# A change to a kernel

A Trainium2 kernel in raw Bass. Each change is traced through the code before it is run; then its result is given, and at the end why.

## The inputs

The reference program's inputs, by name, type and shape:

~~~text
L0_attn_a_x: float32 [8, 512, 128]
L0_attn_a_Wq: float32 [128, 128]
L0_attn_a_Wk: float32 [128, 128]
L0_attn_a_Wv: float32 [128, 128]
L0_attn_a_Wo: float32 [128, 128]
L0_attn_b_W_attn: float32 [384, 128]
L0_attn_b_W_out: float32 [128, 128]
L0_ffn_Ws: float32 [128, 8]
L0_ffn_bs: float32 [8]
L0_ffn_Wg: float32 [8, 128, 344]
L0_ffn_Wu: float32 [8, 128, 344]
L0_ffn_Wd: float32 [8, 344, 128]
L1_attn_a_Wk: float32 [128, 1024]
L1_attn_a_Wv: float32 [128, 1024]
L1_attn_a_Wq: float32 [128, 1024]
L1_attn_a_Wbeta: float32 [128, 16]
L1_attn_a_Wout: float32 [1024, 128]
L1_attn_b_Wq: float32 [128, 128]
L1_attn_b_Wk: float32 [128, 128]
L1_attn_b_Wv: float32 [128, 128]
L1_attn_b_Wp: float32 [128, 128]
L1_attn_b_bp: float32 [128]
L1_attn_b_rel_embed: float32 [256, 128]
L1_ffn_gate_w: float32 [8, 128]
L1_ffn_down_w: float32 [8, 64, 128]
L1_ffn_down_b: float32 [8, 64]
L1_ffn_up_w: float32 [8, 128, 64]
L1_ffn_up_b: float32 [8, 128]
~~~

## The kernel

This version passes the check below. Parts that the changes do not touch are left out, as marked.

~~~python
from contextlib import ExitStack
import concourse.bass as bass
from concourse import mybir
F32 = mybir.dt.float32
BF16 = mybir.dt.bfloat16
ACT = mybir.ActivationFunctionType
ALU = mybir.AluOpType
AX = mybir.AxisListType
P = 128
T = 512
NT = T // P
H = 16
HD = P // H
DM = 64
NC2 = H * DM // P
E = 8
# ... lines 17 to 21 left out
KROWS = SLOTS * HD
G4 = 4
NG = H // G4
BLOCKS = [(0, 0), (0, 1), (0, 2), (0, 3), (1, 1), (1, 2), (1, 3), (3, 3), (2, 2), (2, 3)]
SLOT = {b: n for n, b in enumerate(BLOCKS)}
COLS = len(BLOCKS) * P
JOBS = [[0], [1, 3], [2]]
JOB_AT = [0, 512, 1024]
JOB_N = [512, 512, 256]
LAYERS = ["attn_a", "moe_1", "attn_b", "moe_2", "lin_attn", "adapter_1", "rel_attn", "adapter_2"]
def build(nc, a_x, a_wq, a_wk, a_wv, a_wo, b_wattn, b_wout, m_ws, m_bs, m_wg, m_wu, m_wd,
# ... lines 33 to 40 left out
    assert (a_x.shape[1], a_x.shape[2]) == (T, P) and r_rel.shape[0] == 2 * P and 2 * BN == P
    with ExitStack() as ctx:
        def sb(name, shape, dt=F32):
            return ctx.enter_context(nc.sbuf_tensor(name, shape, dt))
        def sem(name):
            return ctx.enter_context(nc.semaphore(name))
        ident = sb("ident", [P, P])
# ... lines 48 to 52 left out
        half = sb("half", [P, 2])
        spread_q = sb("spread_q", [P, 3, H // 2, 2, 8, HD], BF16)
        spread_k = sb("spread_k", [P, 3, H // 2, 2, 8, HD], BF16)
        pick_max = sb("pick_max", [P, G4, P], BF16)
        head_of = sb("head_of", [P, H])
        pair_of = sb("pair_of", [P, 2])
        before = sb("before", [P, E, E])
# ... lines 60 to 66 stand in the diff
        wg = sb("wg", [P, E, F])
        wu = sb("wu", [P, E, F])
        wd = sb("wd", [P, E, NF, P])
        wk_l = sb("wk_l", [P, H * DM])
        wv_l = sb("wv_l", [P, H * DM])
        wq_l = sb("wq_l", [P, H * DM])
        wbeta = sb("wbeta", [P, H])
        wout_l = sb("wout_l", [P, NC2, P])
        gateT = sb("gateT", [P, E])
# ... lines 76 to 84 left out
        xnT = sb("xnT", [P, T])
        values = sb("values", [P, NT, H, HD + 1])
        neg_maxT = sb("neg_maxT", [P, 2, T], BF16)
        WORK = 29900
        work = sb("work", [P, WORK])
        def part(at, shape, dt=F32):
            n = 1
            for d in shape:
                n *= d
            words = n if dt == F32 else (n + 1) // 2
            assert at + words <= WORK, (at + words, WORK)
            ap = work[:, at:at + words]
            if dt != F32:
                ap = ap.bitcast(dt)
            if len(shape) > 1:
                names = "abcd"[:len(shape)]
                ap = ap.rearrange("p (" + " ".join(names) + ") -> p " + " ".join(names),
                                  **dict(zip(names[1:], shape[1:])))
            return ap, at + words
        NSTAGE = 3 + 1 + 4 + 2 + KD + KD
        stage, at = part(0, [NSTAGE, P])
        stage_gate, at = part(at, [P])
        q_st, at = part(0, [H // 2, T], BF16)
# ... lines 108 to 125 stand in the diff
        hidden, at = part(at, [2, NF, T])
        lg, at = part(at, [NT, E])
        gt, at = part(at, [NT, E, E])
        eq, at = part(at, [NT, E, E])
        rank, at = part(at, [NT, E])
        top, at = part(at, [NT])
        lgd, at = part(at, [NT, E])
        ex, at = part(at, [NT, E])
        mix, at = part(at, [NT, E])
        tot, at = part(at, [NT])
        l_qT, at = part(0, [NC2, T])
        l_kT, at = part(at, [NC2, T])
        l_k, at = part(at, [NT, H * DM])
        l_v, at = part(at, [NT, H * DM])
        l_vk, at = part(at, [NT, H * DM])
        l_sq, at = part(at, [2, T])
        l_wt, at = part(at, [2, NT, P])
        l_st, at = part(at, [2, NT - 1, P])
        l_tmp, at = part(at, [2, NT, P])
        l_beta, at = part(at, [NT, H])
        l_inv, at = part(at, [2, NT, H])
        pooled, at = part(0, [1])
        pool_rep, at = part(at, [P])
        d_hid, at = part(at, [KD, T])
        d_up, at = part(at, [KD, P])
        d_lg, at = part(at, [E])
        d_negm, at = part(at, [1])
        d_ex, at = part(at, [E])
        d_z, at = part(at, [1])
        d_p, at = part(at, [E])
        d_gt, at = part(at, [E, E])
        d_eq, at = part(at, [E, E])
        d_rank, at = part(at, [E])
        d_w, at = part(at, [E])
        d_s, at = part(at, [1])
        d_w4, at = part(at, [KD])
        d_wT, at = part(at, [P])
        psum = ctx.enter_context(nc.psum_tensor("banks", [P, 8, 512], F32))
        def bank(n):
            return psum[:, n, :]
        loaded = sem("loaded")
        const = sem("constants")
        zeroed = sem("zeroed")
        stage_T = sem("stage_transposed")
        weights = sem("weights_ready")
        started = sem("turn_started")
        x_in = sem("x_loaded")
        step = sem("vector_step")
        x_done = sem("layer_done")
        normed = sem("norm_stats")
        rstd_ok = sem("norm_rstd")
        pool_step = sem("pool_step")
        xn_ok = sem("norm_rows")
# ... lines 179 to 181 left out
        a_hi = sem("attn_part_hi")
        a_res = sem("attn_part_rest")
        a_mid = sem("attn_part_mid")
        a_lo = sem("attn_part_lo")
# ... lines 186 to 188 left out
        a_kst = sem("attn_k_stacked")
        a_s1 = sem("attn_scores_rows")
        a_max = sem("attn_row_max")
        a_mparts = sem("attn_max_parts")
        a_maxT = sem("attn_max_transposed")
        a_mrow = sem("attn_max_rows")
# ... lines 195 to 200 stand in the diff
        a_y = sem("attn_out_projected")
        r_shift = sem("rel_q_shifted")
        r_qm = sem("rel_q_masked")
        r_rel_ok = sem("rel_products")
        r_even = sem("rel_even_blocks")
        r_odd = sem("rel_odd_blocks")
# ... lines 207 to 285 left out
        ] + [(wd[0:n, :, j, :], m_wd[:, f0:f0 + n, :].rearrange("e f d -> f e d")) for j, (f0, n) in enumerate(FT)]
        LOADED = 16 * len(loads)
        @block.sync
        def _(sp):
            with nc.allow_non_contiguous_dma(reason="biases by partition"):
                for dst, src in loads:
                    sp.dma_start(dst, src).then_inc(loaded, 16)
# ... lines 293 to 300 left out
        def pool_norm(eng, n):
            eng.wait_ge(normed, 8 * n + 8)
            eng.tensor_scalar(rstd[:, :], moments[:, :, 1], EPS, None, ALU.add).then_inc(pool_step, 1)
            eng.wait_ge(pool_step, n + 1)
            eng.tensor_tensor(rstd[:, :], rstd[:, :], half[:, 1:2].to_broadcast([P, NT]),
                              ALU.pow).then_inc(rstd_ok, 1)
# ... lines 307 to 316 stand in the diff
                                      pattern=[[0, H], [1, IC]], channel_multiplier=-1).then_inc(r_diag, 1)
        def pool_lin(eng):
            eng.wait_ge(xnT_ok, 5)
            eng.memset(l_st[:, :, :, :], 0.0).then_inc(l_zero, 1)
            eng.wait_ge(l_ssc, 1)
            eng.tensor_tensor(l_inv[:, :, :, :], l_inv[:, :, :, :],
                              half[:, 0:1].unsqueeze(2).unsqueeze(3).to_broadcast([P, 2, NT, H]),
                              ALU.pow).then_inc(l_norm, 1)
            eng.wait_ge(l_bok, 1)
            for c in range(NC2 + 2):
                if c < NC2:
                    eng.wait_ge(l_vks, c + 1)
                    v = l_v[:, :, P * c:P * c + P].rearrange("p t (r d) -> p t r d", r=2)
                    eng.tensor_tensor(v, v, l_beta[:, :, 2 * c:2 * c + 2].unsqueeze(3)
                                      .to_broadcast([P, NT, 2, DM]), ALU.mult).then_inc(l_bv, 1)
# ... lines 332 to 337 left out
        def _(eng):
            zeros = [ident, identb, mask_qk, mask_kq, spread_q, spread_k, pick_max, neg_maxT]
            for z in zeros:
                eng.memset(z[...], 0.0).then_inc(zeroed, 1)
            for o in (keep_ge, head_of, pair_of, before, ones):
# ... lines 343 to 345 left out
            eng.memset(values[:, :, :, HD:HD + 1], 1.0).then_inc(zeroed, 1)
            eng.wait_ge(zeroed, len(zeros) + 8)
            for m in (ident, identb):
# ... lines 349 to 359 left out
            for spread, of_slot in ((spread_q, Q_PART), (spread_k, K_PART)):
                for slot, x_part in enumerate(of_slot):
                    v = spread[:, x_part, :, :, slot, :]
                    eng.affine_select(out=v, in_=v, compare_op=ALU.not_equal, fill=1.0, base=0,
                                      pattern=[[-16, H // 2], [-8, 2], [-1, HD]],
                                      channel_multiplier=1).then_inc(const, 1)
                    n_const += 1
            for p3 in range(3):
                eng.wait_ge(const, n_const)
                eng.affine_select(out=pick_max[:, :, :], in_=pick_max[:, :, :], compare_op=ALU.not_equal,
                                  fill=1.0, base=-G4 * p3, pattern=[[-1, G4], [0, P]],
                                  channel_multiplier=1).then_inc(const, 1)
                n_const += 1
            for tab, n, width in ((head_of, H, HD), (pair_of, 2, DM)):
# ... lines 374 to 380 left out
            assert n_const == CONSTS
# ... lines 382 to 393 left out
                pool_rel(eng)
                pool_norm(eng, 7)
                eng.nop().then_inc(ended, 1)
                eng.wait_ge(started, b + 1)
        def act_norm(eng, n):
            eng.wait_ge(xn_T, n + 1)
# ... lines 400 to 411 stand in the diff
                eng.wait_ge(a_maxT, NG * n + G + 1)
                if G >= 2:
                    eng.wait_ge(a_s2, 3 * (H * n + G4 * (G - 1)))
                eng.activation(neg_maxT[0:3 * G4, G % 2, :], bank(6 + G % 2)[0:3 * G4, 0:T // 2].bitcast(BF16),
                               ACT.Copy).then_inc(a_mrow, 1)
            max_rows(0)
            for h in range(H):
                if h >= 2:
                    eng.wait_ge(a_pv, H * n + h - 1)
                for j in range(3):
# ... lines 422 to 429 stand in the diff
            eng.wait_ge(m_lgd, n + 1)
            eng.activation(ex[:, :, :], lgd[:, :, :], ACT.Exp).then_inc(m_ex, 1)
            for i in range(E * NF):
                w = FT[i % NF][1]
                eng.wait_ge(m_g, E * NF * n + i + 1)
                if i >= 2:
                    eng.wait_ge(m_h, E * NF * n + i - 1)
                eng.activation(silu[0:w, i % 2, :], bank(i % 2)[0:w, :], ACT.Silu).then_inc(m_silu, 1)
        def act_lin(eng):
            eng.wait_ge(l_bz, 1)
            eng.activation(l_beta[:, :, :], bank(6)[:, 0:NT * H].rearrange("p (t h) -> p t h", t=NT),
                           ACT.Exp, scale=-1.0).then_inc(l_be, 1)
            for i in range(2 * NC2):
                dst = (l_qT, l_kT)[i % 2][:, i // 2, :]
                eng.wait_ge(l_pq, i + 1)
                eng.activation(dst, bank(i % 2), ACT.Copy).then_inc(l_qk, 1)
# ... lines 446 to 449 left out
            def columns(c):
                eng.wait_ge(l_oT, c + 1)
                eng.activation(l_kT[:, c, :], bank(6 + c % 2), ACT.Copy).then_inc(l_oTs, 1)
            for c in range(NC2):
# ... lines 454 to 458 left out
                for r in range(2):
                    own = slice(DM * r, DM * r + DM)
                    i = eng.activation(l_st[own, c % 2, :, own],
                                       bank(2 + c % 2)[own, 0:(NT - 1) * P].rearrange("p (u d) -> p u d", d=P)[:, :, own],
                                       ACT.Copy)
# ... lines 464 to 468 left out
        def act_adapter(eng, n):
# ... lines 470 to 476 left out
            eng.activation(d_wT[0:E, :], bank(5)[0:E, 0:P], ACT.Copy).then_inc(d_wTs, 1)
        def act_rel(eng):
            act_parts(eng, 2, float(HD) ** -0.5)
            for i in range(P // 8):
                eng.wait_ge(r_rel_ok, 2 * i + 2)
                v = bank((2 * i + 1) % 4).rearrange("p (i t h) -> p h t i", i=8, t=NT)
                eng.activation(sc[:, :, 1:10:4, 8 * i:8 * i + 8], v[:, :, 1:4, :], ACT.Copy)
                eng.activation(sc[:, :, 3, 8 * i:8 * i + 8], v[:, :, 3, :], ACT.Copy).then_inc(r_odd, 1)
            def exps(h):
# ... lines 486 to 488 left out
                for n, (t, bk, col) in enumerate(ROW_JOBS):
                    eng.wait_ge(r_max, 4 * h + (3 if n == 1 else n + 1))
                    eng.activation(r_prob[:, h % 2, at[t]:at[t] + (t + 1) * P],
                                   bank(bk)[:, col:col + (t + 1) * P], ACT.Exp,
                                   bias=r_neg_max[:, h % 2, t:t + 1]).then_inc(r_p, 1)
            def columns(h):
                for j in range(2):
                    eng.wait_ge(r_pT, 3 * h + j + 1)
                    if h >= 2:
                        eng.wait_ge(a_pv, 2 * H + h - 1)
                    eng.activation(r_probT[:, h % 2, JOB_AT[j]:JOB_AT[j] + JOB_N[j]],
                                   bank(5 + (3 * h + j) % 2)[:, 0:JOB_N[j]], ACT.Copy).then_inc(r_pTa, 1)
            for i in range(1, H + 2):
                if i <= H:
# ... lines 503 to 508 stand in the diff
        def _(eng):
            eng.wait_ge(weights, 6)
            with eng.Fori(0, B) as b:
                act_norm(eng, 0)
                act_attn(eng, 0, float(HD) ** -0.5)
                act_norm(eng, 1)
# ... lines 515 to 529 left out
        def pe_norm(eng, n):
            for t in range(NT):
                eng.wait_ge(xn_ok, 4 * n + t + 1)
                m = eng.transpose(bank(7)[:, P * t:P * t + P], xn[:, t, :], ident[:, :])
            m.then_inc(xn_T, 1)
        def pe_stack(eng, n, w):
            eng.wait_ge(xnT_ok, (0, 2, 6)[n] + 1)
            eng.matmul(bank(0), w[:, 0, :], xnT[:, :], start=True, stop=True).then_inc(a_proj, 1)
            eng.matmul(bank(1), w[:, 1, :], xnT[:, :], start=True, stop=True).then_inc(a_proj, 1)
            for t in range(NT):
                m = eng.matmul(bank(2)[:, P * t:P * t + P], xnT[:, P * t:P * t + P], w[:, 2, :],
                               start=True, stop=True)
            m.then_inc(a_proj, 1)
            for i in range(H):
                g, w2 = i // 2, i % 2
                if g == 0:
                    eng.wait_ge(a_hi, 2 * n + w2 + 1)
                    eng.wait_ge(a_mid, 2 * n + w2 + 1)
                    eng.wait_ge(a_lo, 2 * n + w2 + 1)
                if i >= 4:
# ... lines 550 to 558 stand in the diff
                m = eng.transpose(bank(0)[:, P * t:P * t + P], xn[:, t, :], ident[:, :])
            m.then_inc(a_oT, 1)
            eng.wait_ge(a_oTs, n + 1)
            for t in range(NT):
                m = eng.matmul(bank(1)[:, P * t:P * t + P], xnT[:, P * t:P * t + P], w[:, 3, :],
                               start=True, stop=bias is None)
                if bias is not None:
                    m = eng.matmul(bank(1)[:, P * t:P * t + P], ones[0:1, 0:P], bias, start=False, stop=True)
            m.then_inc(a_y, 1)
        def rows_of(G):
            return ([[(hh, 3, 0)] for hh in range(G4)] + [[(hh, 2, 0)] for hh in range(G4)] +
                    [[(r, t, 0), (r + 2, t, (t + 1) * P)] for t in (1, 0) for r in range(2)])
        NROW = len(rows_of(0))
# ... lines 572 to 574 left out
        def pe_attn(eng, n, w):
            pe_stack(eng, n, w)
            def score_rows(G, jobs):
                for i in jobs:
                    k = NROW * G + i
                    if k == 2:
                        eng.wait_ge(a_v, n + 1)
                    if k >= 3:
                        eng.wait_ge(a_max, NROW * NG * n + k - 2)
                    for hh, t, col in rows_of(G)[i]:
                        h, N = G4 * G + hh, (t + 1) * P
# ... lines 586 to 592 left out
            def max_columns(G):
                eng.wait_ge(a_mparts, NG * n + G + 1)
                if G >= 2:
                    eng.wait_ge(a_o, NG * n + G - 1)
                for t in range(NT):
                    m = eng.transpose(bank(6 + G % 2)[0:3 * G4, P // 2 * t:P // 2 * (t + 1)].bitcast(BF16),
                                      max_part[:, G % 2, t, 0:3 * G4], identb[:, :])
                m.then_inc(a_maxT, 1)
            def score_columns(h):
                G, hh = h // G4, h % G4
                if hh == 0:
                    eng.wait_ge(a_mrow, NG * n + G + 1)
                for j in range(3):
# ... lines 606 to 608 left out
                    for s in JOBS[j]:
                        N = T - P * s
                        eng.matmul(bank(3 + j)[:, col:col + N], stacked(k_st, h, slice(P * s, P * s + P)),
                                   stacked(q_st, h, slice(P * s, T)), start=True, stop=False)
                        eng.matmul(bank(3 + j)[:, col:col + P], identb[:, :], mask_kq[:, :],
                                   start=False, stop=False)
                        m = eng.matmul(bank(3 + j)[:, col:col + N], pick_max[:, hh, :],
                                       neg_maxT[:, G % 2, P * s:T], start=False, stop=True)
                        col += N
                    m.then_inc(a_s2, 1)
# ... lines 619 to 631 stand in the diff
            for h in range(H):
                G = h // G4
                score_columns(h)
                if G < NG - 1:
# ... lines 636 to 644 stand in the diff
            for t in range(NT):
                eng.matmul(bank(6)[:, E * t:E * t + E], xnT[:, P * t:P * t + P], ws[:, :], start=True, stop=False)
                m = eng.matmul(bank(6)[:, E * t:E * t + E], ones[0:1, 0:P], bs_row[:, :], start=False, stop=True)
            m.then_inc(m_logit, 1)
            def down(e):
                eng.wait_ge(m_h, NF * (E * n + e + 1))
                if e >= 2:
                    eng.wait_ge(m_acc, E * n + e - 1)
                for t in range(NT):
                    for j, (_, w) in enumerate(FT):
# ... lines 655 to 658 left out
            for e in range(E):
                for j, (f0, w) in enumerate(FT):
# ... lines 661 to 663 left out
                    eng.matmul(bank(i % 2)[0:w, :], wg[:, e, f0:f0 + w], xnT[:, :],
# ... lines 665 to 667 left out
                    eng.matmul(bank(2 + i % 2)[0:w, :], wu[:, e, f0:f0 + w], xnT[:, :],
# ... lines 669 to 672 left out
        def pe_lin(eng):
            eng.wait_ge(xnT_ok, 5)
            for t in range(NT):
                m = eng.matmul(bank(6)[:, H * t:H * t + H], xnT[:, P * t:P * t + P], wbeta[:, :],
# ... lines 677 to 685 left out
            for i in range(2 * NC2):
                if i >= 2:
                    eng.wait_ge(l_qk, i - 1)
                eng.matmul(bank(i % 2), (wq_l, wk_l)[i % 2][:, P * (i // 2):P * (i // 2) + P], xnT[:, :],
# ... lines 690 to 693 left out
                eng.matmul(bank(2 + i % 2), xnT[:, P * t:P * t + P],
# ... lines 695 to 737 left out
            def transposes(c):
# ... lines 739 to 741 left out
                for t in range(NT):
                    m = eng.transpose(bank(6 + c % 2)[:, P * t:P * t + P], l_v[:, t, P * c:P * c + P], ident[:, :])
# ... lines 744 to 758 left out
        def pe_adapter(eng, n):
            eng.wait_ge(xnT_ok, (6, 8)[n])
            for k in range(KD):
                eng.matmul(bank(k), downT[:, k, :], xnT[:, :], start=True, stop=True).then_inc(d_dn, 1)
            eng.wait_ge(d_pool, n + 1)
            eng.matmul(bank(6)[:, 0:E], pool_rep[:, :], gateT[:, :], start=True, stop=True).then_inc(d_gate_ok, 1)
            eng.wait_ge(d_ws, n + 1)
            eng.transpose(bank(5)[0:E, 0:P], d_w[:, :], ident[:, :]).then_inc(d_wTp, 1)
# ... lines 767 to 769 left out
            for t in range(NT):
                o = bank(4)[:, P * t:P * t + P]
                for k in range(KD):
                    eng.matmul(o, d_hid[:, k, P * t:P * t + P], d_up[:, k, :], start=(k == 0), stop=False)
                m = eng.matmul(o, d_wT[0:E, :], up_b[:, :], start=False, stop=True)
            m.then_inc(d_y, 1)
# ... lines 776 to 793 stand in the diff
                    k = 3 * h + j
                    if k >= 2:
                        eng.wait_ge(r_sum, k - 1)
                    else:
                        eng.wait_ge(r_even, P // 8)
                        eng.wait_ge(r_odd, P // 8)
                        eng.wait_ge(a_kst, 3 * H // 2)
                    col = 0
                    for s in JOBS[j]:
                        N = T - P * s
                        eng.matmul(bank(k % 2)[:, col:col + N], stacked(k_st, h, slice(P * s, P * s + P)),
                                   stacked(q_st, h, slice(P * s, T)), start=True, stop=False)
# ... lines 806 to 809 left out
            def rows(h):
                eng.wait_ge(r_sum, 3 * (h + 1))
                for i, (t, bk, col) in enumerate(ROW_JOBS):
                    if h >= 1 and i != 2:
                        eng.wait_ge(r_p, 4 * (h - 1) + (1, 3, 3, 4)[i])
                    for s in range(t + 1):
                        m = eng.transpose(bank(bk)[:, col + P * s:col + P * s + P], sc[:, h, SLOT[(s, t)], :],
                                          ident[:, :])
                    if i != 1:
                        m.then_inc(r_sT, 1)
            def columns(h):
                at = {0: 0, 1: P, 2: 3 * P, 3: 6 * P}
                eng.wait_ge(r_p, 4 * (h + 1))
                for j in range(3):
# ... lines 824 to 830 left out
                    first = JOB_AT[j] // P
                    for b in range(first, first + JOB_N[j] // P):
                        s, t = BLOCKS[b]
                        m = eng.transpose(bank(5 + k % 2)[:, P * (b - first):P * (b - first) + P],
                                          r_prob[:, h % 2, at[t] + P * s:at[t] + P * s + P], ident[:, :])
                    m.then_inc(r_pT, 1)
            def weigh(h):
                G, hh = h // G4, h % G4
                eng.wait_ge(r_pTa, 2 * h + 2)
# ... lines 840 to 852 stand in the diff
                if 1 <= i <= H:
# ... lines 854 to 861 stand in the diff
            eng.wait_ge(loaded, LOADED)
            eng.wait_ge(const, CONSTS)
            for n in range(NSTAGE):
                m = eng.transpose(bank(n // 4)[:, P * (n % 4):P * (n % 4) + P], stage[:, n, :], ident[:, :])
                if n % 4 == 3 or n == NSTAGE - 1:
                    m.then_inc(stage_T, 1)
            eng.transpose(bank(6)[:, 0:E], stage_gate[0:E, :], ident[0:E, 0:E]).then_inc(stage_T, 1)
            eng.wait_ge(weights, 6)
# ... lines 870 to 889 left out
        def _(eng):
            steps = [0]
            def link(ins):
                steps[0] += 1
                ins.then_inc(step, 1)
                eng.wait_ge(step, steps[0])
            def flat(n):
                return bank(n).rearrange("p (t d) -> p t d", t=NT)
            def norm(n):
# ... lines 899 to 908 left out
                for t in range(NT):
                    eng.tensor_scalar(xn[:, t, :], x[:, t, :], moments[:, t, 0:1], rstd[:, t:t + 1],
                                      ALU.subtract, ALU.mult).then_inc(xn_ok, 1)
            def add_to_x(bk):
                eng.tensor_tensor(x[:, :, :], x[:, :, :], flat(bk), ALU.add).then_inc(x_done, 1)
            def parts_of_qk(n, scale):
# ... lines 915 to 939 stand in the diff
                    o[:, :, :, 0:HD], inv[:, G % 2, :, :].unsqueeze(3).to_broadcast([P, NT, G4, HD]),
                    ALU.mult).then_inc(a_o, 1)
            def attn(n, scale):
                parts_of_qk(n, scale)
                def row_max(G, jobs):
                    for i in jobs:
                        k = NROW * (NG * n + G) + i
                        eng.wait_ge(a_s1, k + 1)
                        job = rows_of(G)[i]
                        hh, t, _ = job[0]
                        src = bank((NROW * G + i) % 3)[:, 0:len(job) * (t + 1) * P]
                        src = src.rearrange("p (h k) -> p h k", h=len(job))
                        hs = slice(hh, hh + 2 * len(job) - 1, 2)
                        eng.tensor_reduce(neg_max[:, G % 2, t, hs], src, AX.X, ALU.max,
                                          negate=True).then_inc(a_max, 1)
                def split_max(G):
                    b = G % 2
                    eng.wait_ge(a_max, NROW * (NG * n + G + 1))
                    hi, mid, lo = (max_part[:, b, :, G4 * p:G4 * p + G4] for p in range(3))
                    link(eng.tensor_copy(hi, neg_max[:, b, :, :]))
                    link(eng.tensor_tensor(max_res[:, b, :, :], neg_max[:, b, :, :], hi, ALU.subtract))
                    link(eng.tensor_copy(mid, max_res[:, b, :, :]))
                    eng.tensor_tensor(lo, max_res[:, b, :, :], mid, ALU.subtract).then_inc(a_mparts, 1)
                row_max(0, range(NROW))
# ... lines 964 to 974 stand in the diff
                add_to_x(1)
            def moe(n):
                eng.wait_ge(m_logit, n + 1)
                link(eng.tensor_copy(lg[:, :, :], bank(6)[:, 0:NT * E].rearrange("p (t e) -> p t e", t=NT)))
                link(eng.tensor_reduce(top[:, :], lg[:, :, :], AX.X, ALU.max))
                eng.tensor_tensor(lgd[:, :, :], lg[:, :, :], top[:, :].unsqueeze(2).to_broadcast([P, NT, E]),
                                  ALU.subtract).then_inc(m_lgd, 1)
                mine = lg[:, :, :].unsqueeze(3).to_broadcast([P, NT, E, E])
                other = lg[:, :, :].unsqueeze(2).to_broadcast([P, NT, E, E])
                link(eng.tensor_tensor(eq[:, :, :, :], other, mine, ALU.is_equal))
                link(eng.tensor_tensor(eq[:, :, :, :], eq[:, :, :, :],
                                       before[:, :, :].unsqueeze(1).to_broadcast([P, NT, E, E]), ALU.mult))
                link(eng.tensor_tensor(gt[:, :, :, :], other, mine, ALU.is_gt))
                link(eng.tensor_tensor(gt[:, :, :, :], gt[:, :, :, :], eq[:, :, :, :], ALU.add))
                link(eng.tensor_reduce(rank[:, :, :], gt[:, :, :, :], AX.X, ALU.add))
                eng.wait_ge(m_ex, n + 1)
                link(eng.scalar_tensor_tensor(out=mix[:, :, :], in0=rank[:, :, :], scalar=2.0, in1=ex[:, :, :],
                                              op0=ALU.is_lt, op1=ALU.mult))
                link(eng.tensor_reduce(tot[:, :], mix[:, :, :], AX.X, ALU.add))
                link(eng.reciprocal(tot[:, :], tot[:, :]))
                eng.tensor_tensor(mix[:, :, :], mix[:, :, :], tot[:, :].unsqueeze(2).to_broadcast([P, NT, E]),
                                  ALU.mult).then_inc(m_mix, 1)
                def add(e):
# ... lines 998 to 1002 left out
                    for t in range(NT):
                        i = eng.scalar_tensor_tensor(out=x[:, t, :], in0=bank(4 + e % 2)[:, P * t:P * t + P],
                                                     scalar=mix[:, t, e:e + 1], in1=x[:, t, :],
                                                     op0=ALU.mult, op1=ALU.add)
# ... lines 1007 to 1010 left out
                for e in range(E):
                    for j, (_, w) in enumerate(FT):
# ... lines 1013 to 1017 left out
                        eng.tensor_tensor(hidden[0:w, e % 2, j, :], silu[0:w, i % 2, :], bank(2 + i % 2)[0:w, :],
                                          ALU.mult).then_inc(m_h, 1)
# ... lines 1020 to 1022 left out
            def lin():
                eng.wait_ge(l_be, 1)
                link(eng.tensor_scalar(l_beta[:, :, :], l_beta[:, :, :], 1.0, None, ALU.add))
# ... lines 1026 to 1035 left out
                link(eng.tensor_scalar(l_inv[:, :, :, :], l_inv[:, :, :, :], 1e-12, None, ALU.max))
                link(eng.reciprocal(l_inv[:, :, :, :], l_inv[:, :, :, :]))
                link(eng.tensor_scalar(l_inv[:, 0, :, :], l_inv[:, 0, :, :], float(DM) ** -0.5, None, ALU.mult))
                eng.wait_ge(l_kv, 2 * NC2)
                def scale_values(c):
                    src = l_v[:, :, P * c:P * c + P].rearrange("p t (r d) -> p t r d", r=2)
                    dst = l_vk[:, :, P * c:P * c + P].rearrange("p t (r d) -> p t r d", r=2)
                    eng.tensor_tensor(dst, src,
                                      l_inv[:, 1, :, 2 * c:2 * c + 2].unsqueeze(3).to_broadcast([P, NT, 2, DM]),
                                      ALU.mult).then_inc(l_vks, 1)
                def mask_scores(c):
                    for r in range(2):
# ... lines 1048 to 1051 left out
                        eng.tensor_tensor(l_wt[:, r, :, :], flat(r),
                                          keep_ge[:, :].unsqueeze(1).to_broadcast([P, NT, P]),
                                          ALU.mult).then_inc(l_wts, 1)
                def scale_out(c):
# ... lines 1056 to 1060 left out
                    eng.tensor_tensor(dst, o,
                                      l_inv[:, 0, :, 2 * c:2 * c + 2].unsqueeze(3).to_broadcast([P, NT, 2, DM]),
                                      ALU.mult).then_inc(l_ts, 1)
# ... lines 1064 to 1074 left out
            def adapter(n):
                eng.wait_ge(xnT_ok, (6, 8)[n])
                link(eng.tensor_reduce(pooled[:, 0:1], xnT[:, :], AX.X, ALU.add))
                eng.tensor_scalar(pool_rep[:, :], ones[:, :], pooled[:, 0:1], 1.0 / T, ALU.mult,
                                  ALU.mult).then_inc(d_pool, 1)
                eng.wait_ge(d_gate_ok, n + 1)
                link(eng.tensor_copy(d_lg[:, :], bank(6)[:, 0:E]))
                eng.tensor_reduce(d_negm[:, 0:1], d_lg[:, :], AX.X, ALU.max, negate=True).then_inc(d_lgs, 1)
                eng.wait_ge(d_exs, n + 1)
                link(eng.reciprocal(d_z[:, 0:1], d_z[:, 0:1]))
                link(eng.tensor_scalar(d_p[:, :], d_ex[:, :], d_z[:, 0:1], None, ALU.mult))
                mine = d_p[:, :].unsqueeze(2).to_broadcast([P, E, E])
                other = d_p[:, :].unsqueeze(1).to_broadcast([P, E, E])
                link(eng.tensor_tensor(d_eq[:, :, :], other, mine, ALU.is_equal))
                link(eng.tensor_tensor(d_eq[:, :, :], d_eq[:, :, :], before[:, :, :], ALU.mult))
                link(eng.tensor_tensor(d_gt[:, :, :], other, mine, ALU.is_gt))
                link(eng.tensor_tensor(d_gt[:, :, :], d_gt[:, :, :], d_eq[:, :, :], ALU.add))
                link(eng.tensor_reduce(d_rank[:, :], d_gt[:, :, :], AX.X, ALU.add))
                link(eng.scalar_tensor_tensor(out=d_w[:, :], in0=d_rank[:, :], scalar=2.0, in1=d_p[:, :],
                                              op0=ALU.is_lt, op1=ALU.mult))
                link(eng.tensor_reduce(d_s[:, 0:1], d_w[:, :], AX.X, ALU.add))
                link(eng.tensor_scalar(d_s[:, 0:1], d_s[:, 0:1], 1e-8, None, ALU.add))
                link(eng.reciprocal(d_s[:, 0:1], d_s[:, 0:1]))
                eng.tensor_scalar(d_w[:, :], d_w[:, :], d_s[:, 0:1], None, ALU.mult).then_inc(d_ws, 1)
                eng.wait_ge(d_ws, n + 1)
                link(eng.tensor_scalar(d_w4[:, :], d_w[:, 0:E:2], pair_of[:, 0:1], None, ALU.mult))
                link(eng.scalar_tensor_tensor(out=d_w4[:, :], in0=d_w[:, 1:E:2], scalar=pair_of[:, 1:2],
                                              in1=d_w4[:, :], op0=ALU.mult, op1=ALU.add))
                for k in range(KD):
                    i = eng.tensor_scalar(d_up[:, k, :], upT[:, k, :], d_w4[:, k:k + 1], None, ALU.mult)
                i.then_inc(d_ups, 1)
                eng.wait_ge(d_y, n + 1)
                add_to_x(4)
            def rel():
                parts_of_qk(2, float(HD) ** -0.5)
                def mask_q(c):
# ... lines 1111 to 1123 stand in the diff
                    eng.wait_ge(r_rel_ok, 2 * i + 1)
                    v = bank((2 * i) % 4).rearrange("p (i t h) -> p h t i", i=8, t=NT)
                    q8 = slice(8 * i, 8 * i + 8)
# ... lines 1127 to 1134 stand in the diff
                def add(h):
                    for j in range(3):
                        k = 3 * h + j
                        eng.wait_ge(r_main, k + 1)
                        b = JOB_AT[j] // P
                        v = sc[:, h, b:b + JOB_N[j] // P, :].rearrange("p b i -> p (b i)")
                        eng.tensor_tensor(v, v, bank(k % 2)[:, 0:JOB_N[j]], ALU.add).then_inc(r_sum, 1)
                def row_max(h):
                    for i, (t, bk, col) in enumerate(ROW_JOBS):
                        eng.wait_ge(r_sT, 3 * h + (1, 2, 2, 3)[i])
                        eng.tensor_reduce(r_neg_max[:, h % 2, t:t + 1], bank(bk)[:, col:col + (t + 1) * P], AX.X,
                                          ALU.max, negate=True).then_inc(r_max, 1)
                def column(h):
                    eng.wait_ge(r_pT, 3 * h + 3)
                    if h >= 2:
                        eng.wait_ge(a_pv, 2 * H + h - 1)
                    eng.tensor_copy(r_probT[:, h % 2, JOB_AT[2]:JOB_AT[2] + JOB_N[2]],
                                    bank(5 + (3 * h + 2) % 2)[:, 0:JOB_N[2]]).then_inc(r_pTv, 1)
                for i in range(H + 3):
                    if i < H:
                        add(i)
                    if 1 <= i <= H:
                        row_max(i - 1)
                    if 2 <= i <= H + 1:
                        column(i - 2)
                    if i >= 4 and (i - 4) % G4 == G4 - 1:
                        heads_out(2, (i - 4) // G4, 7, r_rden)
                heads_out(2, NG - 1, 7, r_rden)
                eng.wait_ge(a_y, 3)
# ... lines 1164 to 1174 stand in the diff
            eng.tensor_copy(upT[:, 2:4, :], b4[4][:, 0:2, :]).then_inc(weights, 1)
            eng.wait_ge(stage_T, (NSTAGE + 3) // 4 + 1)
            eng.tensor_copy(gateT[:, :], bank(6)[:, 0:E]).then_inc(weights, 1)
            eng.wait_ge(const, CONSTS)
            with eng.Fori(0, B) as b:
                steps[0] = 0
                norm(0)
                attn(0, float(HD) ** -0.5)
                norm(1)
                moe(0)
                norm(2)
                attn(1, float(P) ** -0.5)
# ... lines 1187 to 1219 left out
~~~

## The check

Each version is built for the chip and then run in the instruction-level simulator with its race detector on. The run must end, and the outputs must be finite and agree with the reference within bounds. A version can fail by a data race, a semaphore race, a deadlock, NaN or inf, wrong values, a read of memory that it has not written, or a refusal by the build. The simulator fills memory that was never written with NaN and refuses most reads of bytes that still belong to an earlier tile.

## Change 1, to the kernel above

~~~diff
--- before.py
+++ after.py
@@ -60,7 +60,8 @@
         w_a = sb("w_a", [P, 4, P])
         w_b = sb("w_b", [P, 4, P])
         w_r = sb("w_r", [P, 4, P])
-        relT = sb("relT", [P, 3 * P])
+        relT = sb("relT", [P, 2, 3 * P], BF16)
+        rel_res = sb("rel_res", [P, 2 * P])
         bp_row = sb("bp_row", [1, P])
         ws = sb("ws", [P, E])
         bs_row = sb("bs_row", [1, E])
@@ -108,18 +109,20 @@
         k_st, at = part(at, [H // 2, T], BF16)
         ring_at = at
         res, at = part(ring_at, [2, T])
-        parts, at = part(at, [2, 3, T], BF16)
+        k_parts, at = part(at, [3, T], BF16)
+        q_parts, at = part(ring_at + 3072, [3, T + 2], BF16)
+        qk_part = lambda w, n: (q_parts[:, n, 1:T + 1], k_parts[:, n, :])[w]
         prob, at = part(at, [2, COLS])
         neg_max, at = part(at, [2, NT, G4])
         max_res, at = part(at, [2, NT, G4])
         max_part, at = part(at, [2, NT, 4 * G4], BF16)
         rden, at = part(at, [2, NT, G4])
-        IC = 32
-        q_masked, at = part(ring_at, [2, IC, NT * H])
-        q_shift, at = part(at, [T + 4])
+        IC = 16
+        q_masked, at = part(ring_at, [2, 2, IC, NT * H], BF16)
+        assert at <= ring_at + 3072
         r_prob, _ = part(ring_at, [2, COLS])
         r_probT, at2 = part(ring_at + 2 * COLS, [2, COLS])
-        sc, at = part(max(at, at2), [H, len(BLOCKS), P])
+        sc, at = part(at2, [H, len(BLOCKS), P])
         r_neg_max, at = part(at, [2, NT])
         r_rden, at = part(at, [2, NT, G4])
         silu, at = part(0, [2, T])
@@ -195,6 +198,8 @@
         a_s2 = sem("attn_scores_columns")
         a_prob = sem("attn_probabilities")
         a_pv = sem("attn_weighted_values")
+        a_cols = sem("attn_group_columns")
+        a_rows = sem("attn_group_rows")
         a_o = sem("attn_heads_out")
         a_oT = sem("attn_out_transposed")
         a_oTs = sem("attn_out_columns")
@@ -307,10 +312,10 @@
         def pool_split(eng, n):
             for w in range(2):
                 eng.wait_ge(a_res, 2 * n + w + 1)
-                eng.tensor_copy(parts[:, w, 1, :], res[:, w, :]).then_inc(a_mid, 1)
+                eng.tensor_copy(qk_part(w, 1), res[:, w, :]).then_inc(a_mid, 1)
         def pool_rel(eng):
             for c in range(P // IC):
-                eng.wait_ge(r_even, 4 * (c + 1))
+                eng.wait_ge(r_even, IC // 8 * (c + 1))
                 for b in (0, 4, 7, 8):
                     v = sc[:, :, b, IC * c:IC * c + IC]
                     eng.affine_select(out=v, in_=v, compare_op=ALU.is_gt, fill=0.0, base=IC * c,
@@ -400,12 +405,17 @@
             eng.activation(xnT[:, :], bank(7), ACT.Copy).then_inc(xnT_ok, 1)
         def act_parts(eng, n, scale):
             eng.wait_ge(a_proj, 3 * n + 1)
-            eng.activation(parts[:, 0, 0, :], bank(0), ACT.Copy, scale=scale).then_inc(a_hi, 1)
+            eng.activation(qk_part(0, 0), bank(0), ACT.Copy, scale=scale).then_inc(a_hi, 1)
             eng.wait_ge(a_proj, 3 * n + 2)
-            eng.activation(parts[:, 1, 0, :], bank(1), ACT.Copy).then_inc(a_hi, 1)
+            eng.activation(qk_part(1, 0), bank(1), ACT.Copy).then_inc(a_hi, 1)
             for g in range(H // 2):
                 eng.wait_ge(a_spread, H * n + 2 * g + 1)
                 eng.activation(q_st[:, g, :], bank(3 + 2 * g % 4), ACT.Copy).then_inc(a_qst, 1)
+        def group_columns(eng, n, G, bk):
+            eng.wait_ge(a_pv, H * n + G4 * (G + 1))
+            if G >= 1:
+                eng.wait_ge(a_rows, NG * n + G)
+            eng.activation(xnT[:, :], bank(bk), ACT.Copy).then_inc(a_cols, 1)
         def act_attn(eng, n, scale):
             act_parts(eng, n, scale)
             def max_rows(G):
@@ -422,8 +432,11 @@
                     eng.wait_ge(a_s2, 3 * (H * n + h) + j + 1)
                     eng.activation(prob[:, h % 2, JOB_AT[j]:JOB_AT[j] + JOB_N[j]],
                                    bank(3 + j)[:, 0:JOB_N[j]], ACT.Exp).then_inc(a_prob, 1)
+                if h % G4 == 0 and h > 0:
+                    group_columns(eng, n, h // G4 - 1, 6 + (h // G4 - 1) % 2)
                 if h % G4 == G4 - 1 and h < H - 1:
                     max_rows(h // G4 + 1)
+            group_columns(eng, n, NG - 1, 6 + (NG - 1) % 2)
             eng.wait_ge(a_oT, n + 1)
             eng.activation(xnT[:, :], bank(0), ACT.Copy).then_inc(a_oTs, 1)
         def act_moe(eng, n):
@@ -503,6 +516,9 @@
                     exps(i - 1)
                 if i >= 2:
                     columns(i - 2)
+                if i >= 5 and (i - 5) % G4 == G4 - 1:
+                    group_columns(eng, 2, (i - 5) // G4, 7)
+            group_columns(eng, 2, NG - 1, 7)
             eng.wait_ge(a_oT, 3)
             eng.activation(xnT[:, :], bank(0), ACT.Copy).then_inc(a_oTs, 1)
         @block.scalar
@@ -550,9 +566,21 @@
                     eng.wait_ge((a_qst, a_kst)[w2], H // 2 * n + g - 1)
                 for x_part in range(3):
                     spread = (spread_q, spread_k)[w2][:, x_part, g].rearrange("p r s d -> p (r s d)")
-                    m = eng.matmul(bank(3 + i % 4), spread, parts[:, w2, x_part, :],
+                    m = eng.matmul(bank(3 + i % 4), spread, qk_part(w2, x_part),
                                    start=(x_part == 0), stop=(x_part == 2))
                 m.then_inc(a_spread, 1)
+        def weigh_columns(eng, bk, h, p_cols):
+            row = 32 * (h % G4)
+            for s in range(NT):
+                at = P * SLOT[(s, s)]
+                m = eng.matmul(bank(bk)[row:row + HD + 1, P * s:T], values[:, s, h, :],
+                               p_cols[:, h % 2, at:at + T - P * s], start=(s == 0), stop=(s == NT - 1))
+            m.then_inc(a_pv, 1)
+        def group_rows(eng, n, G, bk):
+            eng.wait_ge(a_cols, NG * n + G + 1)
+            for t in range(NT):
+                m = eng.transpose(bank(bk)[:, P * t:P * t + P], xnT[:, P * t:P * t + P], ident[:, :])
+            m.then_inc(a_rows, 1)
         def pe_out(eng, n, w, bias):
             eng.wait_ge(a_o, NG * (n + 1))
             for t in range(NT):
@@ -619,13 +647,7 @@
             def weigh(h):
                 G, hh = h // G4, h % G4
                 eng.wait_ge(a_prob, 3 * (H * n + h + 1))
-                for t in range(NT):
-                    o = bank(6 + G % 2)[:, (G4 * t + hh) * (HD + 1):(G4 * t + hh + 1) * (HD + 1)]
-                    for s in range(t + 1):
-                        b = SLOT[(s, t)]
-                        m = eng.matmul(o, prob[:, h % 2, P * b:P * b + P], values[:, s, h, :],
-                                       start=(s == 0), stop=(s == t))
-                m.then_inc(a_pv, 1)
+                weigh_columns(eng, 6 + G % 2, h, prob)
             score_rows(0, range(NROW))
             max_columns(0)
             chunks = [range(0, 3), range(3, 6), range(6, 9), range(9, NROW)]
@@ -636,9 +658,12 @@
                     score_rows(G + 1, chunks[h % G4])
                 if h >= 1:
                     weigh(h - 1)
+                if h % G4 == 1 and G >= 1:
+                    group_rows(eng, n, G - 1, 6 + (G - 1) % 2)
                 if h % G4 == G4 - 1 and G < NG - 1:
                     max_columns(G + 1)
             weigh(H - 1)
+            group_rows(eng, n, NG - 1, 6 + (NG - 1) % 2)
             pe_out(eng, n, w, None)
         def pe_moe(eng, n):
             eng.wait_ge(xnT_ok, 2 * n + 2)
@@ -776,18 +801,19 @@
         def pe_rel(eng, w):
             pe_stack(eng, 2, w)
             eng.wait_ge(a_v, 3)
-            eng.wait_ge(r_shift, 1)
             eng.wait_ge(a_qst, 3 * H // 2)
             for i in range(P // 8):
                 for par in range(2):
                     k = 2 * i + par
                     if i >= 2:
                         eng.wait_ge((r_even, r_odd)[par], i - 1)
-                    eng.wait_ge(r_qm, 8 * i // IC + 1)
+                    eng.wait_ge(r_qm, 2 * (8 * i // IC + 1))
                     for q in range(8 * i, 8 * i + 8):
                         first = (P * par - q) % (2 * P)
-                        m = eng.matmul(bank(k % 4)[:, 64 * (q % 8):64 * (q % 8) + 64], relT[:, first:first + P],
-                                       q_masked[:, (q // IC) % 2, q % IC, :], start=True, stop=True)
+                        for n, (rp, qp) in enumerate([(0, 0), (0, 1), (1, 0)]):
+                            m = eng.matmul(bank(k % 4)[:, 64 * (q % 8):64 * (q % 8) + 64],
+                                           relT[:, rp, first:first + P], q_masked[:, (q // IC) % 2, qp, q % IC, :],
+                                           start=(n == 0), stop=(n == 2))
                     m.then_inc(r_rel_ok, 1)
             def qk(h):
                 for j in range(3):
@@ -840,13 +866,7 @@
                 eng.wait_ge(r_pTv, h + 1)
                 if hh == 0 and G >= 1:
                     eng.wait_ge(a_o, 2 * NG + G)
-                for t in range(NT):
-                    o = bank(7)[:, (G4 * t + hh) * (HD + 1):(G4 * t + hh + 1) * (HD + 1)]
-                    for s in range(t + 1):
-                        b = SLOT[(s, t)]
-                        m = eng.matmul(o, r_probT[:, h % 2, P * b:P * b + P], values[:, s, h, :],
-                                       start=(s == 0), stop=(s == t))
-                m.then_inc(a_pv, 1)
+                weigh_columns(eng, 7, h, r_probT)
             for i in range(H + 3):
                 if i < H:
                     qk(i)
@@ -854,8 +874,11 @@
                     rows(i - 1)
                 if 2 <= i <= H + 1:
                     columns(i - 2)
+                if i >= 4 and (i - 4) % G4 == G4 - 1:
+                    group_rows(eng, 2, (i - 4) // G4, 7)
                 if i >= 3:
                     weigh(i - 3)
+            group_rows(eng, 2, NG - 1, 7)
             pe_out(eng, 2, w, bp_row[:, :])
         @block.tensor
         def _(eng):
@@ -915,25 +938,24 @@
                 for w in range(2):
                     eng.wait_ge(a_hi, 2 * n + w + 1)
                     eng.scalar_tensor_tensor(out=res[:, w, :], in0=bank(w), scalar=(scale, 1.0)[w],
-                                             in1=parts[:, w, 0, :], op0=ALU.mult,
+                                             in1=qk_part(w, 0), op0=ALU.mult,
                                              op1=ALU.subtract).then_inc(a_res, 1)
                 if n == 2:
-                    eng.tensor_scalar(q_shift[:, 1:T + 1], bank(0), scale, None, ALU.mult)
-                    eng.memset(q_shift[:, 0:1], 0.0).then_inc(r_shift, 1)
+                    eng.memset(q_parts[:, 0:2, 0:1], 0.0).then_inc(r_shift, 1)
                 eng.wait_ge(a_proj, 3 * n + 3)
                 eng.tensor_copy(values[:, :, :, 0:HD], bank(2).rearrange("p (t h d) -> p t h d", t=NT, h=H))\
                    .then_inc(a_v, 1)
                 for w in range(2):
                     eng.wait_ge(a_res, 2 * n + w + 1)
                     eng.wait_ge(a_mid, 2 * n + w + 1)
-                    eng.tensor_tensor(parts[:, w, 2, :], res[:, w, :], parts[:, w, 1, :],
+                    eng.tensor_tensor(qk_part(w, 2), res[:, w, :], qk_part(w, 1),
                                       ALU.subtract).then_inc(a_lo, 1)
                 for g in range(H // 2):
                     eng.wait_ge(a_spread, H * n + 2 * g + 2)
                     eng.tensor_copy(k_st[:, g, :], bank(3 + (2 * g + 1) % 4)).then_inc(a_kst, 1)
             def heads_out(n, G, bk, inv):
-                eng.wait_ge(a_pv, H * n + G4 * (G + 1))
-                o = bank(bk)[:, 0:NT * G4 * (HD + 1)].rearrange("p (t h d) -> p t h d", t=NT, h=G4)
+                eng.wait_ge(a_rows, NG * n + G + 1)
+                o = bank(bk).rearrange("p (t h d) -> p t h d", t=NT, h=G4)
                 link(eng.reciprocal(inv[:, G % 2, :, :].unsqueeze(3), o[:, :, :, HD:HD + 1]))
                 eng.tensor_tensor(
                     xn[:, :, HD * G4 * G:HD * G4 * (G + 1)].rearrange("p t (h d) -> p t h d", h=G4),
@@ -964,11 +986,11 @@
                 split_max(0)
                 for G in range(NG):
                     if G < NG - 1:
-                        row_max(G + 1, range(0, 3))
+                        row_max(G + 1, range(0, NROW // 2))
                     if G >= 1:
                         heads_out(n, G - 1, 6 + (G - 1) % 2, rden)
                     if G < NG - 1:
-                        row_max(G + 1, range(3, NROW))
+                        row_max(G + 1, range(NROW // 2, NROW))
                         split_max(G + 1)
                 heads_out(n, NG - 1, 6 + (NG - 1) % 2, rden)
                 eng.wait_ge(a_y, n + 1)
@@ -1111,13 +1133,15 @@
                     if c == 0:
                         eng.wait_ge(r_shift, 1)
                         eng.wait_ge(a_spread, 3 * H)
+                        eng.wait_ge(a_lo, 6)
                     if c >= 2:
                         eng.wait_ge(r_rel_ok, 2 * (IC // 8) * (c - 1))
-                    src = q_shift[:, 0:T].rearrange("p (t i) -> p i t", t=NT)[:, IC * c:IC * c + IC, :]
-                    eng.tensor_tensor(q_masked[:, c % 2, :, :].rearrange("p i (t h) -> p i t h", t=NT),
-                                      src.unsqueeze(3).to_broadcast([P, IC, NT, H]),
-                                      head_of[:, :].unsqueeze(1).unsqueeze(1).to_broadcast([P, IC, NT, H]),
-                                      ALU.mult).then_inc(r_qm, 1)
+                    for n in range(2):
+                        src = q_parts[:, n, 0:T].rearrange("p (t i) -> p i t", t=NT)[:, IC * c:IC * c + IC, :]
+                        eng.tensor_tensor(q_masked[:, c % 2, n, :, :].rearrange("p i (t h) -> p i t h", t=NT),
+                                          src.unsqueeze(3).to_broadcast([P, IC, NT, H]),
+                                          head_of[:, :].unsqueeze(1).unsqueeze(1).to_broadcast([P, IC, NT, H]),
+                                          ALU.mult).then_inc(r_qm, 1)
                 mask_q(0)
                 mask_q(1)
                 for i in range(P // 8):
@@ -1127,8 +1151,8 @@
                     eng.tensor_copy(sc[:, :, 0:9:4, q8], v[:, :, 0:3, :])
                     eng.tensor_copy(sc[:, :, 7, q8], v[:, :, 3, :])
                     eng.tensor_copy(sc[:, :, 2:7:4, q8], v[:, :, 2:4, :]).then_inc(r_even, 1)
-                    if i % 4 == 3 and i // 4 + 2 < P // IC:
-                        mask_q(i // 4 + 2)
+                    if i % 2 == 1 and i // 2 + 2 < P // IC:
+                        mask_q(i // 2 + 2)
                 eng.wait_ge(r_odd, P // 8)
                 eng.wait_ge(r_even, P // 8)
                 eng.wait_ge(r_diag, 4 * (P // IC))
@@ -1164,11 +1188,16 @@
                 add_to_x(1)
             for n in range((NSTAGE + 3) // 4):
                 eng.wait_ge(stage_T, n + 1)
+            for n in (6, 7):
+                eng.memset(bank(n), 0.0)
             b4 = [bank(n).rearrange("p (j d) -> p j d", d=P) for n in range(8)]
             eng.tensor_copy(w_b[:, :, :], b4[0]).then_inc(weights, 1)
             eng.tensor_copy(w_r[:, :, :], b4[1]).then_inc(weights, 1)
-            eng.tensor_copy(relT[:, 0:2 * P], bank(2)[:, 0:2 * P])
-            eng.tensor_copy(relT[:, 2 * P:3 * P], bank(2)[:, 0:P])
+            link(eng.tensor_copy(relT[:, 0, 0:2 * P], bank(2)[:, 0:2 * P]))
+            eng.tensor_copy(relT[:, 0, 2 * P:3 * P], bank(2)[:, 0:P])
+            link(eng.tensor_tensor(rel_res[:, :], bank(2)[:, 0:2 * P], relT[:, 0, 0:2 * P], ALU.subtract))
+            eng.tensor_copy(relT[:, 1, 0:2 * P], rel_res[:, :])
+            eng.tensor_copy(relT[:, 1, 2 * P:3 * P], rel_res[:, 0:P])
             eng.tensor_copy(downT[:, 0:2, :], b4[2][:, 2:4, :]).then_inc(weights, 1)
             eng.tensor_copy(downT[:, 2:4, :], b4[3][:, 0:2, :])
             eng.tensor_copy(upT[:, 0:2, :], b4[3][:, 2:4, :]).then_inc(weights, 1)
~~~

### Trace

1. The hunks in order.
- relT becomes `[P, 2, 3P]` BF16, with new `rel_res`.
- parts becomes `k_parts` and `q_parts` (at `ring_at + 3072`), IC goes 32 to 16, `q_masked` becomes BF16 and `sc` moves to `at2`.
- New semaphores are `a_cols` and `a_rows`.
- `pool_split` and `pool_rel` take new names and a new r_even count.
- ACT gains `group_columns` (a bank copied into `xnT`) in attn and rel.
- PE gains `weigh_columns` and `group_rows`. attn and rel call them, and the relative products become three BF16 matmuls.
- DVE gets a `heads_out` that waits a_rows, a different row_max split and a two-part `mask_q`.
- DVE setup gains memsets of banks 6 and 7, two `link` calls and the relT split.

2. Work layout. `res` takes 2·512 = 1024 words, so `k_parts` runs from ring+1024 to ring+1792. `prob` then needs 2·1280 = 2560 words, ending at ring+4352. `q_parts` takes 3·514/2 = 771 words from ring+3072, inside the span of `prob`. Are they live together? `q_parts` is last read by the spreads in attn. Exps follow a_s2, whose matmuls follow the spreads on PE, so that overlap is ordered. `q_masked` is 2·2·16·64/2 = 2048 words, so it ends at ring+2048 and the assert holds. It covers `res` and `k_parts`; `mask_q` waits `a_spread` 3·H and the new `a_lo` 6, which closes both. `r_prob` ends at ring+2560, `r_probT` spans ring+2560 to ring+5120, and `sc` starts at ring+5120, clear of `q_parts`.

3. `q_parts[:, 0:2, 0:1]` is zeroed under `r_shift`, and columns 1..T come from ACT (part 0) and Pool (part 1). `mask_q` reads columns 0..511. `a_lo` is incremented by an instruction after `a_mid`, so waiting for `a_lo` 6 covers the Pool write; `a_spread` covers ACT's. The PE wait `2 * (8i // 16 + 1)` matches two `r_qm` increments per chunk: 2 at i=0, 8 at i=7, 16 at i=15. No gap here.

4. `weigh_columns`: rows start at 0, 32, 64, 96 and span 17 partitions. s=0 covers all 512 columns with start, then s=3 covers columns 384..511. The diagonal slots are 0, 4, 8, 7, and the needed column ranges 0–511, 512–895, 1024–1279, 896–1023 match JOBS. Each head uses its own quadrant, so the flags are separate (the Trainium skill's PSUM page: zero regions go by bank and quadrant). Rows 17..31 of each quadrant are never written by these matmuls, yet `group_columns` copies the full bank; the setup memset is what makes them written.

5. That memset, in setup on DVE:
`for n in range((NSTAGE + 3) // 4): eng.wait_ge(stage_T, n + 1)`
`for n in (6, 7): eng.memset(bank(n), 0.0)`.
The printed copies of `downT` and `upT`, two blocks at a time up to index 4, give KD = 4, so NSTAGE = 18 and the last wait is stage_T >= 5. What does PE do? It does 18 transposes into banks 0..4, raising stage_T at n = 3, 7, 11, 15, 17, hence to 5. Next, with no wait between, comes `eng.transpose(bank(6)[:, 0:E], stage_gate[0:E, :], ident[0:E, 0:E]).then_inc(stage_T, 1)`, the sixth increment. DVE waits for 6 only later, just before `gateT` reads bank 6.

6. Is there another order between that transpose and the memset? PE's printed waits before it are `loaded` and `const`, neither raised by DVE after the memset. DVE's wait for 5 is satisfied by the transpose before. Nothing runs in either direction. Both write bank 6, columns 0..7, all partitions. The PSUM page calls a TensorE write and a VectorE write on one bank and quadrant at once a `PSUM_COLLISION`, with no arbitration. If the memset lands last, `gateT` becomes zeros as well. This is an unordered pair on every schedule. Bank 7 is free of it in setup.

7. The two setup `link` calls raise `step` to 2, then the loop sets `steps[0] = 0`. Is `step` cleared before the first pass? Between the setup and `norm(0)` no clear is printed; any clearing sits in left-out lines. If none precedes the loop, the first in-loop waits for 1 and 2 are already met. That leaves same-engine read-after-write pairs unordered, which the VectorE page says is unsafe. This is a second, later suspect.

8. attn ordering, middle trip. At PE h=5 `score_columns(5)`, row jobs 3..5, `weigh(4)`, then `group_rows(0)` waiting a_cols 1. ACT issues `group_columns(0)` at h=4 after its exps, waiting a_pv 4, which `weigh(3)` at PE h=4 gives. DVE has done six row maxima before `heads_out(0)`; PE job 5 needs `a_max` for only three of them. At PE h=6, job 8 needs six. No cycle in attn.

9. rel ordering, i=7. PE does `qk(7)`, `rows(6)`, `columns(5)`, then `group_rows(eng, 2, 0, 7)`, which waits `a_cols` NG·2+1 = 9. ACT calls group 0 when `(i - 5) % 4 == 3`, at its i=8, after `exps(7)`. `exps(7)` waits `r_max` 29 or more, from `row_max(7)`, which waits `r_sT` 22. `rows(0..6)` give 21; `rows(7)` is PE's i=8, behind the blocked wait. DVE also stops at i=7 in `heads_out`, before `row_max(7)`. So PE, ACT and DVE wait in a cycle: a hang in the seventh layer.

10. `group_columns` writing `xnT` in attn: its readers, the projections in `pe_stack`, come before `a_pv` on PE, whose matmuls finish in order; later groups wait `a_rows`. The last `a_oTs` copy follows a_oT, raised after `a_o`, itself after `a_rows`. Closed.

11. Forecast. The memset of bank 6 against the gate transpose occurs in setup, before any layer, and no line orders it. The cycle in rel is equally certain but comes seven layers later; the `step` offset lies between them and depends on unprinted lines. The race detector should stop first at the unordered writes to PSUM bank 6.

Verdict before the run: it fails with a data race (chance of passing: 3 in 100).

### Result

The version failed with a data race.

~~~text
PsumBankConflict: PSUM bank conflict (core 0): DVE WRITE(banks) and the earlier PE WRITE(banks) both use PSUM bank 6, partitions 0-31, and nothing orders them: the earlier instruction is PE instruction #19 and engine DVE is only synchronized with PE instructions through #18.
Prior Instruction I-1295 :  PE Matmult out=[dt.float32@banks_set+3072:[[4096, 128], [1, 8]]] in=[dt.float32@ident_set:[[128, 8], [1, 8]], dt.float32@work_set+2304:[[29900, 8], [1, 128]]] start_tensor_calc=True stop_tensor_calc=True is_transpose=True tile_size=(32, 128) tile_position=(0, 0)  update:S[stage_transposed]++1
Current Instruction I-5500 : DVE Memset wait:S[stage_transposed]>=5 out=[dt.float32@banks_set+3072:[[4096, 128], [1, 512]]] mode=Const constant=0 
~~~

## Trying a fix

Steps 5 and 6: the DVE memset waits `stage_transposed` 5 and covers PE #18; the gate transpose is #19, bank 6. The memset must follow the `gateT` copy. Mended too: step 9's cycle, one ACT turn earlier, and step 7's offset, likely real, by waiting on `weights`.

~~~diff
--- before.py
+++ after.py
@@ -517,6 +517,6 @@
                 if i >= 2:
                     columns(i - 2)
-                if i >= 5 and (i - 5) % G4 == G4 - 1:
-                    group_columns(eng, 2, (i - 5) // G4, 7)
+                if i >= 4 and (i - 4) % G4 == G4 - 1:
+                    group_columns(eng, 2, (i - 4) // G4, 7)
             group_columns(eng, 2, NG - 1, 7)
             eng.wait_ge(a_oT, 3)
@@ -1189,20 +1189,23 @@
             for n in range((NSTAGE + 3) // 4):
                 eng.wait_ge(stage_T, n + 1)
-            for n in (6, 7):
-                eng.memset(bank(n), 0.0)
             b4 = [bank(n).rearrange("p (j d) -> p j d", d=P) for n in range(8)]
             eng.tensor_copy(w_b[:, :, :], b4[0]).then_inc(weights, 1)
             eng.tensor_copy(w_r[:, :, :], b4[1]).then_inc(weights, 1)
-            link(eng.tensor_copy(relT[:, 0, 0:2 * P], bank(2)[:, 0:2 * P]))
+            eng.tensor_copy(relT[:, 0, 0:2 * P], bank(2)[:, 0:2 * P])
             eng.tensor_copy(relT[:, 0, 2 * P:3 * P], bank(2)[:, 0:P])
-            link(eng.tensor_tensor(rel_res[:, :], bank(2)[:, 0:2 * P], relT[:, 0, 0:2 * P], ALU.subtract))
+            eng.tensor_copy(downT[:, 0:2, :], b4[2][:, 2:4, :]).then_inc(weights, 1)
+            eng.wait_ge(weights, 3)
+            eng.tensor_tensor(rel_res[:, :], bank(2)[:, 0:2 * P], relT[:, 0, 0:2 * P], ALU.subtract)
+            eng.tensor_copy(downT[:, 2:4, :], b4[3][:, 0:2, :])
+            eng.tensor_copy(upT[:, 0:2, :], b4[3][:, 2:4, :]).then_inc(weights, 1)
+            eng.wait_ge(weights, 4)
             eng.tensor_copy(relT[:, 1, 0:2 * P], rel_res[:, :])
             eng.tensor_copy(relT[:, 1, 2 * P:3 * P], rel_res[:, 0:P])
-            eng.tensor_copy(downT[:, 0:2, :], b4[2][:, 2:4, :]).then_inc(weights, 1)
-            eng.tensor_copy(downT[:, 2:4, :], b4[3][:, 0:2, :])
-            eng.tensor_copy(upT[:, 0:2, :], b4[3][:, 2:4, :]).then_inc(weights, 1)
             eng.tensor_copy(upT[:, 2:4, :], b4[4][:, 0:2, :]).then_inc(weights, 1)
             eng.wait_ge(stage_T, (NSTAGE + 3) // 4 + 1)
             eng.tensor_copy(gateT[:, :], bank(6)[:, 0:E]).then_inc(weights, 1)
+            eng.wait_ge(weights, 6)
+            for n in (6, 7):
+                eng.memset(bank(n), 0.0)
             eng.wait_ge(const, CONSTS)
             with eng.Fori(0, B) as b:
~~~

The memset now follows the wait for `stage_T` 6 and the copy that saves bank 6, and it precedes every `xn_ok` that lets PE write again. The setup leaves `step` at zero. In rel, ACT copies group 0 at i=7, after `exps(6)`, which PE's `rows(6)` already feeds. The six `weights` increments are unchanged. Remaining risks are the left-out clearing of the new semaphores, a hidden race in left-out lines, and the accuracy of the two-part products. Chance of passing: 77 in 100.

The patched version passed the check.

The run confirms the patched version as a whole in the simulator; it was not run on a chip. The patch cures the fault: bank 6 is copied to `gateT` before the memset, and both come after the wait for `stage_T` 6, which the gate transpose raises. The try's "must" is too strict: a memset that PE awaits before that transpose would be ordered too. That no PE write to banks 6 and 7 comes between `weights` 6 and the first `xn_ok` rests on left-out lines; the race detector raised no objection. No part of the change is given up. The moved `group_columns` and the `weights` waits were not run alone. The printed waits close step 9's cycle, so by the code that cycle had to be broken. Whether the two `link` calls had to go depends on the `step` offset, which remains a guess at left-out lines. The wait for `weights` 6 orders only DVE against itself.

## Why change 1 failed

The rule is the Trainium skill's, on its PSUM page: a TensorE write and a VectorE write on one bank and quadrant at once raise `PSUM_COLLISION`, and the VectorE write is mostly dropped. A chip is exposed to that, and a memset landing between transpose and copy would leave `gateT` zero (not run). Before the change, DVE's first access to bank 6 in the setup was the `gateT` copy, behind the sixth `stage_T` increment.

The trace in hindsight. The forecast was right, and steps 5 and 6 decided it.

Step 2 is false at "ending at ring+4352" and "inside the span of `prob`": `at` follows `q_parts`, so `prob` runs from ring+3843 to ring+6403. Step 4 is false at "span 17 partitions": HD is 8, so the span is 9 partitions, and the rows that these matmuls leave unwritten are 9..31, of which the step names only 17..31. Its last clause holds for bank 6 only: the transposes in `pe_norm` write all of bank 7 before the attention.

Step 9's cycle recounts correctly, with 9, 29, 22 and 21, but no run reached it; in the patched version `group_columns` comes at ACT's i = 7. Step 7 rested on left-out lines and stays open; the patched version waits on `weights` and leaves `step` untouched in the setup.

To carry over. When a change adds an access to a PSUM bank, count which increment of the awaited semaphore belongs to the other engine's access to that bank and quadrant. A wait that stops short of it leaves the pair unordered, unless something else orders the two.
